# A change to a kernel

A Trainium2 kernel in Tile. Each change is traced through the code before it is run; then its result is given, and at the end why.

## The kernel

This version passes the check below. Parts that the changes do not touch are left out, as marked.

~~~python
from contextlib import ExitStack
import concourse.bass as bass
import concourse.tile as tile
from concourse import mybir
from concourse._compat import with_exitstack
F32 = mybir.dt.float32
BF = mybir.dt.bfloat16
I32 = mybir.dt.int32
AF = mybir.ActivationFunctionType
ALU = mybir.AluOpType
AX = mybir.AxisListType
PSUM = bass.MemoryType.PSUM
DRAM = bass.MemoryType.DRAM
# ... lines 14 to 20 left out
def general_path(ctx: ExitStack, tc: tile.TileContext, x, src, dst, edge_attr,
                              edge_weight, Wq, bq, Wk, bk, Wv, bv, Wo, bo, lam, out):
    nc = tc.nc
    N, F = x.shape
    E = src.shape[0]
    P = 128
    NH = -(-N // P)
    NREST = N - (NH - 1) * P
    NPART, NFIN = 14, 7
# ... lines 30 to 38 left out
    R = 32
    LOG, ATT, DST = 24, 24, 25
    consts = ctx.enter_context(tc.tile_pool(name="consts", bufs=1))
    dram = ctx.enter_context(tc.tile_pool(name="dram", bufs=1, space=DRAM))
# ... lines 43 to 49 left out
    ident_b = consts.tile([P, P], BF, name="ident_b")
    nc.vector.tensor_copy(ident_b, ident)
    ident_hi = consts.tile([P, P], BF, name="ident_hi")
    nc.vector.tensor_scalar(ident_hi, ident, float(P), None, op0=ALU.mult)
    earlier = consts.tile([P, P], F32, name="earlier")
    nc.vector.tensor_scalar(earlier, jp, 0.0, None, op0=ALU.is_lt)
    later = consts.tile([P, P], F32, name="later")
    nc.vector.tensor_scalar(later, jp, 0.0, None, op0=ALU.is_gt)
    slots = consts.tile([P, P], BF, name="slots")
# ... lines 59 to 69 left out
    def node_rows(t, lo, hi):
        return t[lo * P:hi * P, :].rearrange("(h p) f -> p h f", p=P)
    nc.vector.memset(x_sb[:, NH - 1, :], 0.0)
    for lo in range(0, NH, NPART):
        hi = min(lo + NPART, NH - 1)
        nc.sync.dma_start(x_sb[:, lo:hi, :], node_rows(x, lo, hi))
# ... lines 76 to 87 left out
    with tc.tile_pool(name="wload", bufs=2) as wload, \
            tc.tile_pool(name="wps", bufs=2, space=PSUM) as wps:
        for w, to in ((Wq, wqv[:, 0, :]), (Wv, wqv[:, 1, :]), (Wk, wk), (Wo, wo)):
# ... lines 91 to 95 left out
    edges = tc.alloc_tile_pool(name="edges", bufs=1)
# ... lines 97 to 103 left out
    lo_b = edges.tile([P, J + 1], BF, name="lo_b")
    hi_b = edges.tile([P, J + 1], BF, name="hi_b")
    with tc.tile_pool(name="prep", bufs=1) as prep:
# ... lines 107 to 126 left out
    def one_hots(pool, j, nb, p):
        oh_lo = pool.tile([P, B, P], BF, name="oh_lo")
        oh_hi = pool.tile([P, B, NH], BF, name="oh_hi")
# ... lines 130 to 135 left out
    with tc.tile_pool(name="node", bufs=2) as node, \
            tc.tile_pool(name="node_ps", bufs=2, space=PSUM) as node_ps, \
            tc.tile_pool(name="hist", bufs=4) as hist, \
            tc.tile_pool(name="hist_ps", bufs=1, space=PSUM) as hist_ps:
        for lo in range(0, NH, NPART):
            mean = node.tile([P, NPART, 2], F32, name="mean")
            inv = node.tile([P, NPART, 1], F32, name="inv")
            for i in range(NPART):
                stats = node.tile([P, 6], F32, name="stats", bufs=4)
                nc.vector.bn_stats(stats, x_sb[:, lo + i, :])
                nc.vector.bn_aggr(mean[:, i, :], stats)
            nc.scalar.activation(inv, mean[:, :, 1:2], AF.Sqrt, bias=eps)
            nc.vector.reciprocal(inv, inv)
            q_sb = node.tile([P, NPART, F], F32, name="q_sb")
            for i in range(NPART):
                h = node.tile([P, F], F32, name="h", bufs=3)
                nc.vector.tensor_scalar(h, x_sb[:, lo + i, :], mean[:, i, 0:1], inv[:, i, :],
                                        op0=ALU.subtract, op1=ALU.mult)
                h_ps = node_ps.tile([P, P], F32, name="h_ps")
                nc.tensor.transpose(h_ps, h, ident)
                hT = node.tile([P, P], F32, name="hT", bufs=3)
# ... lines 157 to 172 left out
        upto = hist.tile([P, NH], F32, name="upto", bufs=1)
        nc.vector.tensor_tensor_scan(upto, degree, zeros, 0.0, op0=ALU.add, op1=ALU.add)
        before_ps = hist_ps.tile([P, 1], F32, name="before_ps")
        nc.tensor.matmul(before_ps, later, upto[:, NH - 1:NH], start=True, stop=True)
        before = hist.tile([P, 1], F32, name="before", bufs=1)
        nc.vector.tensor_copy(before, before_ps)
        nc.vector.tensor_scalar(end, upto, before, None, op0=ALU.add)
# ... lines 180 to 192 left out
    with tc.tile_pool(name="work", bufs=3) as work, \
            tc.tile_pool(name="tables", bufs=3) as tables, \
            tc.tile_pool(name="edge_ps", bufs=1, space=PSUM) as edge_ps:
        whole = edge_attr[:J * P, :].rearrange("(p j) f -> p j f", p=P)
        table = start
        for j, nb, p in groups:
# ... lines 199 to 204 left out
            for b in range(nb):
                for i, idx in ((0, src_i), (1, dst_i)):
                    nc.gpsimd.indirect_dma_start(
                        out=qq[:p, b, i, :], out_offset=None, in_=q_table,
                        in_offset=bass.IndirectOffsetOnAxis(ap=idx[:p, j + b:j + b + 1], axis=0))
            oh_lo, oh_hi = one_hots(work, j, nb, p)
            loT_ps = edge_ps.tile([P, B, P], BF, name="loT_ps")
# ... lines 212 to 226 left out
            for b in range(nb):
# ... lines 228 to 231 left out
                nc.vector.scalar_tensor_tensor(same[:p, :p], same_ps[:p, b, :p],
                                               dst_f[:p, j + b:j + b + 1], earlier[:p, :p],
                                               op0=ALU.is_equal, op1=ALU.mult,
                                               accum_out=at[:p, 0, b:b + 1])
            for b in range(nb):
                own = work.tile([P, NH], F32, name="own", bufs=2)
                nc.vector.scalar_tensor_tensor(own[:p], slots[:p, :NH], hi_b[:p, j + b:j + b + 1],
                                               first_ps[:p, b, :], op0=ALU.is_equal, op1=ALU.mult,
# ... lines 240 to 257 left out
            nc.vector.tensor_reduce(line[:p, :nb, :LOG],
                                    prod[:p, :nb].rearrange("p b i (h d) -> p b (i h) d", d=DIM),
                                    AX.X, ALU.add)
# ... lines 261 to 263 left out
            for b in range(nb):
                put = nc.gpsimd.indirect_dma_start(
                    out=ordered, out_offset=bass.IndirectOffsetOnAxis(ap=row[:p, b:b + 1], axis=0),
# ... lines 267 to 270 left out
    W = 512
# ... lines 272 to 274 left out
    with tc.tile_pool(name="scan", bufs=2) as scan, \
            tc.tile_pool(name="scan_ps", bufs=2, space=PSUM) as scan_ps, \
            tc.tile_pool(name="back_ps", bufs=2, space=PSUM) as back_ps:
        last_d, last_m, last_den, last_num = None, None, None, None
        for s in range(NS):
            ls = scan.tile([P, 4, C, R], F32, name="ls", bufs=3)
            nc.sync.dma_start(ls.rearrange("p g c r -> p g (c r)"), lists[s])
            for c0 in range(0, C, NB):
# ... lines 283 to 310 left out
                nc.vector.tensor_tensor_scan(m[:, 1:], far, l_ps, m[:, 0:1], op0=ALU.add, op1=ALU.max)
                fall = scan.tile([P, W], F32, name="fall")
                nc.gpsimd.tensor_tensor(fall, m[:, :W], far, op=ALU.add)
# ... lines 314 to 323 left out
                nc.vector.tensor_tensor_scan(den, keep, e, 0.0 if last_den is None else last_den,
                                             op0=ALU.mult, op1=ALU.add)
                nc.vector.tensor_tensor_scan(num, keep, ew, 0.0 if last_num is None else last_num,
                                             op0=ALU.mult, op1=ALU.add)
# ... lines 328 to 338 left out
    with tc.tile_pool(name="ends", bufs=1) as ends, \
            tc.tile_pool(name="fin", bufs=2) as fin, \
            tc.tile_pool(name="fin_ps", bufs=2, space=PSUM) as fin_ps:
# ... lines 342 to 346 left out
        for g in range(4):
# ... lines 348 to 352 left out
            nc.vector.scalar_tensor_tensor(spot[:, g, :], e_g, -1.0, valid[:, g, :], op0=ALU.add,
                                           op1=ALU.mult)
        nc.vector.tensor_scalar(pen, valid, -1.0, FAR, op0=ALU.add, op1=ALU.mult)
        rows = to_rows(ends, spot, [P, 4, NH], "rows")
        for lo in range(0, NH, NFIN):
            st = fin.tile([P, NFIN, 4, 3 * R], F32, name="st", bufs=3)
            for i in range(NFIN):
                for g in range(4):
                    nc.gpsimd.indirect_dma_start(
                        out=st[:, i, g, :], out_offset=None, in_=states,
                        in_offset=bass.IndirectOffsetOnAxis(ap=rows[:, g, lo + i:lo + i + 1], axis=0))
            part = slice(lo, lo + NFIN)
            top = fin.tile([P, NFIN, LOG], F32, name="top")
            for g in range(4):
                m_g = st[:, :, g, 0:LOG]
# ... lines 368 to 374 left out
            for g in range(4):
                w_g = fin.tile([P, NFIN, LOG], F32, name="w_g")
                nc.vector.tensor_sub(w_g, st[:, :, g, 0:LOG], top)
                nc.scalar.activation(w_g, w_g, AF.Exp, scale=SCALE)
                for i in range(2):
                    part_g = st[:, :, g, (i + 1) * R:(i + 1) * R + LOG]
# ... lines 381 to 399 left out
            for i in range(0, NFIN, B):
# ... lines 401 to 412 left out
                nc.vector.scalar_tensor_tensor(o[:, :nb], o[:, :nb], SLOPE, o[:, :nb], op0=ALU.mult,
                                               op1=ALU.max)
                nc.vector.tensor_add(y[:, i:i + nb], o[:, :nb], x_sb[:, lo + i:lo + i + nb, :])
            hi = min(lo + NFIN, NH - 1)
            nc.sync.dma_start(node_rows(out, lo, hi), y[:, :hi - lo, :])
# ... lines 418 to 420 left out
def ordered_path(ctx: ExitStack, tc: tile.TileContext, flag, x, src, dst, edge_attr, edge_weight,
                 Wq, bq, Wk, bk, Wv, bv, Wo, bo, lam, out):
    nc = tc.nc
    N, F = x.shape
    E = src.shape[0]
    P = 128
    NI = -(-N // P)
    NP = P * NI
    BE, JN = 512, 4
    NB = -(-E // BE)
    S = 5
    T = (NB + S - 1) // S
    G = T - 1
# ... lines 434 to 438 left out
    W = 42
    K3 = 3 * W
    H3 = 3 * HEADS
    R = S * H3
    HEAD = 64
    NU, CU = NI // 2, 7
    CH = 2 * CU
    UN = 2 * P
    LAST = N // 2 - (NU - 1) * P
    assert NI % 2 == 0 and NU % CU == 0 and N % 2 == 0 and 96 <= LAST < P
# ... lines 449 to 454 left out
        of = parts_of(u)
        t = -(-(UN * (u + 1) + NEAR - START * of[0]) // RATE)
        return t + 2 if len(of) == 1 and t < T else None
    dram = ctx.enter_context(tc.tile_pool(name="dram", bufs=1, space=DRAM))
    q_table = dram.tile([NP, F], F32, name="q_table")
    q3_table = dram.tile([3 * NP, F], BF, name="q3_table")
    rel_d = dram.tile([NB, BE], BF, name="rel_d")
    far_d = dram.tile([NB * BE + JN], BF, name="far_d")
    sums = [dram.tile([NP, 2, 2 * H3], F32, name=f"sums{i}") for i in range(S)]
    pinned = {}
    def pin(inst):
        engine = str(inst.ins.engine)
        if engine in pinned:
            tc.add_manual_dep(inst.ins, pinned[engine], mybir.DependencyInfo(
                mybir.DependencyClass.NoSync, mybir.DependencyReason.DATA), reason="in order")
        pinned[engine] = inst.ins.name
        return inst
    consts = ctx.enter_context(tc.tile_pool(name="consts", bufs=1))
# ... lines 473 to 475 left out
    pin(nc.vector.tensor_scalar(ident, jp, 0.0, None, op0=ALU.is_equal))
# ... lines 477 to 485 left out
    nc.vector.tensor_reduce(third, threes, AX.X, ALU.add)
    before = consts.tile([P, 1], F32, name="before")
    nc.vector.tensor_scalar(before, third, -1.0, None, op0=ALU.mult)
    ones3 = consts.tile([3, P], BF, name="ones3")
    nc.vector.memset(ones3, 1.0)
    wq, wv, wk, wo = [consts.tile([P, F], F32, name=n) for n in ("wq", "wv", "wk", "wo")]
    b3 = consts.tile([3, 3, F], BF, name="b3")
    bv3, bk3, bo3 = [b3[:, i, None, :].to_broadcast([3, JN, F]) for i in range(3)]
    bq_all = consts.tile([P, F], F32, name="bq_all")
    inv = consts.tile([P, NI], F32, name="inv")
    shift = consts.tile([P, NI], F32, name="shift")
    blank = jp.bitcast(F32)[:, :2 * 2 * H3]
    nc.vector.memset(blank, 0.0)
    src_i = consts.tile([P, NB, JN], I32, name="src_i")
    att_t = consts.tile([P, NB, JN], F32, name="att_t")
    K4 = 1 + S * JN
    shows = consts.tile([K4, JN, S, W], BF, name="shows")
    ends_t = [consts.tile([K4, P], BF, name=f"ends_t{i}") for i in range(2)]
    for to in ends_t:
        nc.vector.memset(to[0:1, :], 1.0)
    bases = consts.tile([1, T, S], I32, name="bases")
    tops = consts.tile([1, T, S], I32, name="tops")
    heads = consts.tile([1, T, S], I32, name="heads")
    LOOK, QQ = 12, 19
    end = S * G
    edges = ctx.enter_context(ExitStack())
    gath = edges.enter_context(tc.tile_pool(name="gath", bufs=QQ))
    load = edges.enter_context(tc.tile_pool(name="load", bufs=2))
    def rows_in(to, t, q):
        top, cut = (RW - 1) * RC, 96
        pin(q.dma_start(to[0:cut, :], t[:cut * RC].rearrange("(r c) -> r c", c=RC)))
        pin(q.dma_start(to[cut:RW - 1, :], t[cut * RC:top].rearrange("(r c) -> r c", c=RC)))
        pin(q.dma_start(to[RW - 1:RW, :E - top], t[None, top:E]))
    qqs, st, eas, behind, base_v = {}, {}, {}, {}, {}
    def block_rows(t):
        lo = t if t < G else t - 1
        return lo, slice(0, S * G) if t < G else slice(1, S * G + 1)
    def fetch(t):
        if t >= T:
            return
        at, part = block_rows(t)
        relb = None
        if t < G:
            relb = load.tile([K3, S, BE], BF, name="relb")
            pin(nc.sync.dma_start(relb, rel_d[part].rearrange("(s b) e -> s b e", b=G)
                                  [None, :, at, :].to_broadcast([K3, S, BE])))
        far = load.tile([R, BE + 1], BF, name="far", bufs=4)
        lo = t * BE
        of = bass.AP(far_d.tensor, far_d.offset + lo, [[G * BE, S], [0, H3], [1, BE + 1]])
        pin(nc.sync.dma_start(far, of))
        _, base_v[t] = nc.values_load_multi_w_load_instructions(
# ... lines 537 to 548 stand in the diff
            pin(nc.sync.dma_start(
                ea, edge_attr[:end * BE, :].rearrange("(s b p j) f -> p s b (j f)", s=S, b=G, p=P)
                [:, :, t, :]))
    def gather(g):
        if g < end:
            qq = gath.tile([P, JN, F], F32, name="qq")
            for j in range(JN):
                rows = pin(nc.gpsimd.indirect_dma_start(
                    out=qq[:, j, :], out_offset=None, in_=q_table,
                    in_offset=bass.IndirectOffsetOnAxis(
                        ap=src_i[:, g % S * G + g // S, j:j + 1], axis=0)))
                if (g - LOOK, j) in behind:
                    tc.add_manual_dep(rows.ins, behind[g - LOOK, j], mybir.DependencyInfo(
                        mybir.DependencyClass.Sync, mybir.DependencyReason.SCHED_ONLY),
                        reason="close behind the products")
            qqs[g] = qq
    few = {}
    def fetch_few():
        few["i"] = consts.tile([EL, 2], I32, name="few_i")
        for i, t in enumerate((src, dst)):
            pin(nc.sync.dma_start(few["i"][:, i:i + 1], t[end * BE:, None]))
    def gather_few():
        rows = gath.tile([P, JN, F], F32, name="qq")[:EL]
        few["q"], few["ea"] = rows[:, 0:2, :], rows[:, 2, :]
        pin(nc.sync.dma_start(few["ea"], edge_attr[end * BE:, :]))
        for i in range(2):
            pin(nc.gpsimd.indirect_dma_start(
                out=few["q"][:, i, :], out_offset=None, in_=q_table,
                in_offset=bass.IndirectOffsetOnAxis(ap=few["i"][:, i:i + 1], axis=0)))
    def units(t, lo, n, c):
        return t[lo * 2 * P:(lo + n) * 2 * P, :].rearrange("(u p k) c -> p u (k c)", p=P, k=2)
    def nodes_in(to, lo, n, q):
        to = to.rearrange("p (u k) f -> p u (k f)", k=2)
        full = min(lo + n, NU - 1) - lo
        if full < n:
            nc.gpsimd.memset(to[96:, full:, :], 0.0)
            pin(q.dma_start(to[:LAST, full, :],
                            x[(NU - 1) * 2 * P:, :].rearrange("(p k) f -> p (k f)", k=2)))
        pin(q.dma_start(to[:, :full, :], units(x, lo, full, F)))
    with tc.tile_pool(name="prep", bufs=1) as prep, \
            tc.tile_pool(name="node", bufs=2) as node, \
            tc.tile_pool(name="prep_ps", bufs=2, space=PSUM) as prep_ps, \
            tc.tile_pool(name="node_ps", bufs=3, space=PSUM) as node_ps:
        lam_sb = prep.tile([RW, 1], F32, name="lam_sb")
        pin(nc.sync.dma_start(lam_sb, lam[None, :].to_broadcast([RW, 1])))
        w_in = prep.tile([P, 4, F], F32, name="w_in")
        pin(nc.sync.dma_start(w_in[:, 0, :], Wq))
# ... lines 596 to 602 left out
        xq = prep.tile([P, NI, F], F32, name="xq")
        LOADS = [0, 2, 4] + list(range(CU, NU + 1, CU))
        for lo, hi in zip(LOADS, LOADS[1:]):
            nodes_in(xq[:, 2 * lo:2 * hi, :], lo, hi - lo, nc.sync)
# ... lines 607 to 637 left out
        def show():
# ... lines 639 to 641 left out
            nc.vector.tensor_scalar(shows, of, 0.0, -1.0, op0=ALU.is_equal, op1=ALU.mult)
# ... lines 643 to 646 left out
        def turn_edges(of, to, which=range(RB)):
# ... lines 648 to 657 left out
        def of_tile():
            return prep.tile([P, RC], BF, name="of", bufs=2)[:RW]
        def edges_0():
# ... lines 661 to 663 left out
            turn_edges(src_f, src_i, [a])
        def edges_1():
            turn_src(3)
            step = got["step"] = prep.tile([RW, RC + 1], F32, name="step", tag="step")
            pin(nc.gpsimd.tensor_sub(step, dst_f[:, 1:], dst_f[:, :RC + 1]))
        def edges_1a():
            turn_src(0)
        def edges_1b():
            turn_src(1)
        def edges_1c():
            turn_src(2)
        def edges_2():
            turn_edges(weight, att_t, (0, 1))
        def edges_2b():
            turn_edges(weight, att_t, (2, 3))
        def edges_3():
            of = got["cuts"] = of_tile()
            pin(nc.gpsimd.tensor_scalar(of, got["step"][:, :RC], 0.0, -FAR, op0=ALU.is_gt, op1=ALU.mult))
            base_c = prep.tile([RW, RB], F32, name="base_c")
            pin(nc.vector.tensor_copy(base_c, dst_f[:, 1:RC + 1:BE]))
            for a in range(RB):
                part = rel[:, a * BE:(a + 1) * BE]
                pin(nc.vector.tensor_scalar(part, part, base_c[:, a:a + 1], 1.0, op0=ALU.subtract,
                                            op1=ALU.add))
            rel_b = got["rel_b"] = of_tile().rearrange("r (a e) -> r a e", a=RB)
            pin(nc.gpsimd.tensor_copy(rel_b.rearrange("r a (j p) -> r a j p", j=JN),
                                      rel.rearrange("r (a p j) -> r a j p", a=RB, j=JN)))
        def edges_4():
            pin(nc.sync.dma_start(far_d[:NB * BE].rearrange("(r c) -> r c", c=RC), got["cuts"]))
            pin(nc.sync.dma_start(far_d[None, NB * BE:], got["cuts"][0:1, 0:JN]))
            pin(nc.sync.dma_start(rel_d.rearrange("(r a) e -> r a e", a=RB), got["rel_b"]))
        def edges_5():
            bad = got["bad"] = prep.tile([RW, 1], F32, name="bad")
            pin(nc.vector.tensor_reduce(bad, got["step"][:, :RC], AX.X, ALU.min))
        def turn_w(i, to):
            w_ps = prep_ps.tile([P, F], F32, name="t_ps")
            pin(nc.tensor.transpose(w_ps, w_in[:, i, :], ident))
            pin(nc.scalar.copy(to, w_ps))
        def turn_ws():
            for i, to in ((1, wv), (2, wk), (3, wo)):
                turn_w(i, to)
        def biases():
            terms = prep.tile([1, 3, 3, F], BF, name="terms", tag="terms")
            rest = prep.tile([1, 3, F], F32, name="rest")
            pin(nc.vector.tensor_copy(terms[:, 0], b_row))
            pin(nc.vector.tensor_sub(rest, b_row, terms[:, 0]))
            pin(nc.vector.tensor_copy(terms[:, 1], rest))
# ... lines 711 to 731 stand in the diff
            pin(nc.scalar.activation(of, sq, AF.Sqrt, bias=eps, scale=1.0 / F))
            pin(nc.vector.reciprocal(of, of))
            pin(nc.vector.scalar_tensor_tensor(shift[:, lo:hi], total, -0.5, of, op0=ALU.mult,
                                               op1=ALU.mult))
        GN = -(-NI // JN)
        hTs = {}
        def tiles_of(g):
# ... lines 739 to 750 stand in the diff
            for b, i in enumerate(tiles_of(g)):
                pin(nc.tensor.transpose(h_ps[:, b, :], xq[:, i, :], ident))
            hT = hTs[g] = node.tile([P, JN, P], F32, name="hT", bufs=2)
            pin(nc.scalar.activation(hT[:, :n], h_ps[:, :n], AF.Relu))
        def nodes_q(g):
            n = len(tiles_of(g))
            q_ps = node_ps.tile([P, JN, F], F32, name="q_ps")
            for b in range(n):
                pin(nc.tensor.matmul(q_ps[:, b, :], hTs[g][:, b, :], wq, start=(b == 0),
                                     stop=(b == n - 1)))
            q = xq[:, g * JN:g * JN + n, :]
            pin(nc.vector.tensor_add(q, q_ps[:, :n], bq_all[:, None, :].to_broadcast([P, n, F])))
            pin(nc.sync.dma_start(units(q_table, g * 2, n // 2, F),
                                  q.rearrange("p (u k) f -> p u (k f)", k=2)))
            del hTs[g]
        q3s = {}
        def terms_q(g):
            if g < GN:
                n = len(tiles_of(g))
                q = xq[:, g * JN:g * JN + n, :]
                q3 = node.tile([P, JN, 3, F], BF, name="q3", bufs=4)
                q3 = q3s[g] = q3[:, :n]
                pin(nc.scalar.copy(q3[:, :, 0, :], q))
                pin(nc.vector.tensor_sub(q, q, q3[:, :, 0, :]))
            if g > 0:
                n = len(tiles_of(g - 1))
                q = xq[:, (g - 1) * JN:(g - 1) * JN + n, :]
                q3 = q3s.pop(g - 1)
                pin(nc.scalar.copy(q3[:, :, 1, :], q))
                pin(nc.vector.tensor_sub(q3[:, :, 2, :], q, q3[:, :, 1, :]))
                lo = (g - 1) * JN * P
# ... lines 782 to 800 stand in the diff
            if 0 <= g + 1 < GN:
# ... lines 802 to 809 stand in the diff
                fetch_edges(0)
                fetch_few()
        for g in range(LOOK):
            gather(g)
        gather_few()
        edges_4()
        for g in range(GN + 1):
            terms_q(g)
            if g == 3:
                fetch(0)
            if g == 2:
                edges_5()
        bad = got["bad"]
        found = prep.tile([1, 8], F32, name="found")
        bad_ps = prep_ps.tile([1, P], F32, name="t_ps")
        pin(nc.tensor.transpose(bad_ps[:, :RW], bad, ident[:RW, :RW]))
        nc.vector.tensor_reduce(found[:, 0:1], bad_ps[:, :RW], AX.X, ALU.min)
        nc.vector.tensor_scalar(found[:, 0:1], found[:, 0:1], 0.0, None, op0=ALU.is_lt)
        base_f = prep.tile([1, T, S], F32, name="base_f", tag="terms")
        pin(nc.vector.tensor_copy(base_f, bases))
        top_f = tops.bitcast(F32)
        pin(nc.vector.tensor_copy(top_f, tops))
        head_f = heads.bitcast(F32)
        pin(nc.vector.tensor_copy(head_f, heads))
        nc.vector.tensor_sub(head_f[:, 1:], head_f[:, 1:], top_f[:, :T - 1])
        nc.vector.tensor_reduce(found[:, 6:7], head_f[:, 1:].rearrange("o t s -> o (t s)"), AX.X, ALU.min)
        nc.vector.tensor_scalar(found[:, 6:7], found[:, 6:7], 0.5, None, op0=ALU.is_lt)
        nc.vector.tensor_sub(top_f, top_f, base_f)
        nc.vector.tensor_reduce(found[:, 1:2], top_f.rearrange("o t s -> o (t s)"), AX.X, ALU.max)
        nc.vector.tensor_scalar(found[:, 1:2], found[:, 1:2], float(W) - 0.5, None, op0=ALU.is_gt)
        halo = prep.tile([1, 8], F32, name="halo")
        nc.vector.tensor_tensor(halo[:, 1:S], base_f[:, 0, 1:S], base_f[:, 1, 1:S], op=ALU.is_equal)
        nc.vector.tensor_reduce(found[:, 2:3], halo[:, 1:S], AX.X, ALU.max)
        nc.vector.tensor_sub(halo[:, 0:S - 2], base_f[:, 1, 2:S], base_f[:, 0, 1:S - 1])
        nc.vector.tensor_scalar(halo[:, 0:S - 2], halo[:, 0:S - 2], float(W) - 0.5, None, op0=ALU.is_lt)
        nc.vector.tensor_reduce(found[:, 3:4], halo[:, 0:S - 2], AX.X, ALU.max)
        far = top_f
        nc.vector.tensor_sub(far, base_f, due)
        nc.vector.tensor_reduce(found[:, 4:5], far, AX.XY, ALU.min)
        nc.vector.tensor_scalar(found[:, 4:5], found[:, 4:5], -float(NEAR), None, op0=ALU.is_lt)
        nc.vector.tensor_reduce(found[:, 5:6], far[:, 0:2], AX.XY, ALU.max)
        nc.vector.tensor_scalar(found[:, 5:6], found[:, 5:6], float(NEAR), None, op0=ALU.is_gt)
        nc.vector.tensor_reduce(found[:, 7:8], found[:, 0:7], AX.X, ALU.max)
        nc.vector.tensor_copy(flag, found[:, 7:8])
    fin = ctx.enter_context(tc.tile_pool(name="fin", bufs=2))
    def unit_in(to, u):
        to = to.rearrange("p k f -> p (k f)")
# ... lines 857 to 870 left out
    class Nodes:
# ... lines 872 to 875 left out
        def load_x(self, to=None):
# ... lines 877 to 879 left out
        def load_sums(self, to=None, more=None):
            self.ab = fin.tile([P, JN, 2, 2 * H3], F32, name="ab", bufs=3) if to is None else to
            for i, u in enumerate(self.of):
                both = slice(2 * i, 2 * i + 2)
                of = parts_of(u)
                def rows(s):
                    return (sums[s][u * UN:(u + 1) * UN].rearrange("(p k) i c -> p k (i c)", p=P))
                pin(nc.sync.dma_start(self.ab[:, both].rearrange("p k i c -> p k (i c)"), rows(of[0])))
                if len(of) > 1:
                    pin(nc.scalar.dma_start(more[:, both].rearrange("p k i c -> p k (i c)"), rows(of[1])))
        def normalize(self, lo, hi):
            if lo == 0 and self.h is None:
                self.h = fin.tile([P, JN, F], F32, name="h", bufs=4)
            for b in range(lo, min(hi, self.n)):
                n = 2 * self.of[b // 2] + b % 2
                pin(nc.scalar.activation(self.h[:, b, :], self.x[:, b, :], AF.Relu,
                                         bias=shift[:, n:n + 1], scale=inv[:, n:n + 1]))
        def scores(self):
            n = self.n
            score = self.score = fin.tile([P, JN, HEADS], F32, name="score")
            scores_of(self.ab[:, :n], score[:, :n])
# ... lines 901 to 940 left out
    for t in range(0, T - 1, 2):
        if len(todo) > 1 and todo[1][0] <= t:
            pairs[t] = Nodes([todo.pop(0)[1], todo.pop(0)[1]])
    rest = [u for _, u in todo] + [u for u in range(NU) if stored_at(u) is None]
    rest = [Nodes(rest[i:i + 2]) for i in range(0, len(rest), 2)]
    with tc.tile_pool(name="work", bufs=2) as work, \
            tc.tile_pool(name="scan", bufs=2) as scan, \
            tc.tile_pool(name="ps", bufs=1, space=PSUM) as ps:
        ks, eTs, qds, q_ps, ohs, lTs = {}, {}, {}, {}, {}, {}
        def one_hots(g):
            if g < end:
                oh = ohs[g] = work.tile([K3, BE], BF, name="oh", bufs=5)
                d = st[g // S]["relb"][:, g % S, :]
                pin(nc.scalar.activation(d, d, AF.Abs, bias=before[:K3]))
# ... lines 955 to 962 left out
        def project(g):
# ... lines 964 to 968 left out
            del eTs[g]
        def spread_q(g):
            s, d = g % S, st[g // S]
            qd_ps = q_ps[g] = ps.tile([P, JN, F], F32, name="qd_ps", bufs=2)
            for j in range(JN):
                pin(nc.tensor.matmul(qd_ps[:, j, :], ohs[g][:, j * P:(j + 1) * P],
                                     d["win"][:, s, :], start=(j == 0), stop=(j == JN - 1)))
            qds[g] = work.tile([P, JN, F], F32, name="qd")
            pin(nc.scalar.copy(qds[g], qd_ps))
            del ohs[g]
        def logits(g):
# ... lines 980 to 986 left out
            pin(nc.vector.tensor_reduce(lTs[t][:, :, s, :],
                                        prod.rearrange("p j i (h d) -> p j (i h) d", d=DIM), AX.X,
                                        ALU.add))
            del ks[g], qds[g], q_ps[g], qqs[g]
        last = {}
        ends_ab = scan.tile([P, len(rest) * JN, 2, 2 * H3], F32, name="ends_ab", bufs=1)
        for i in range(2):
            ends_t.append(scan.tile([K4, P], BF, name=f"ends_t{i + 2}", bufs=1))
# ... lines 995 to 999 left out
        def turn_logits(t):
# ... lines 1001 to 1004 left out
            st[t]["l"] = l_ps.rearrange("r p j -> r (p j)")
            if t == 0:
                l_few = scan.tile([R, HEAD], F32, name="l_few", bufs=1)
                pin(nc.scalar.copy(l_few, st[t]["l"][:, :HEAD]))
                pin(nc.sync.dma_start(l_end[:R - H3, :], l_few[H3:, :]))
        def logits_few():
# ... lines 1011 to 1022 left out
            pin(nc.vector.tensor_reduce(l, prod.rearrange("p i (h d) -> p (i h) d", d=DIM), AX.X,
                                        ALU.add))
# ... lines 1025 to 1029 left out
        def scan_on(t):
            d = st[t]
            n = BE if t < G else HEAD
            u = d["u"] = scan.tile([R, BE], F32, name="u", bufs=3)
            pin(nc.vector.tensor_tensor_scan(u[:, :n], d["far"][:, :n], d["l"] if t < G else l_end,
                                             last.get("u", -FAR), op0=ALU.add, op1=ALU.max))
            last["u"] = u[:, BE - 1:]
            if t > 0:
                head = st[t - 1]["head"] = scan.tile([R, HEAD], F32, name="head")
                pin(nc.vector.tensor_tensor_scan(head[:, ::-1], d["far"][:, HEAD:0:-1],
                                                 u[:, HEAD - 1::-1], -FAR, op0=ALU.add, op1=ALU.max))
        def scan_back(t):
            d = st[t]
            if t < G:
                m = d["m"] = scan.tile([R, BE], F32, name="m")
                pin(nc.vector.tensor_tensor_scan(m[:, ::-1], d["far"][:, BE:0:-1], d["u"][:, ::-1],
                                                 d["head"][:, 0:1], op0=ALU.add, op1=ALU.max))
            else:
                head = st[t - 1]["head"]
                m = d["m"] = scan.tile([R, HEAD], F32, name="m_end", bufs=1)
                pin(nc.vector.tensor_sub(m, head, l_end))
        def turn_max(t):
            d = st[t]
            n, width = (P, BE) if t < G else (HEAD // JN, HEAD)
            m_ps = d["mT"] = small([P, JN, R], "m_ps")
            for j in range(JN):
                pin(nc.tensor.transpose(m_ps[:n, j, :], d["m"][:, j:width:JN], ident[:R, :R]))
        def powers(t):
            d = st[t]
            back = d["back"] = work.tile([P, JN, S, 2, H3], F32, name="back")
            mT = d["mT"].rearrange("p j (s c) -> p j s c", s=S)
            if t < G:
                e = back[:, :, :, 0, :]
                pin(nc.vector.tensor_sub(e, lTs[t], mT))
                pin(nc.scalar.activation(e, e, AF.Exp, scale=SCALE))
                del lTs[t]
            else:
                n = HEAD // JN
                pin(nc.scalar.activation(back[:n, :, :, 0, :], mT[:n], AF.Exp, scale=-SCALE))
        def weigh_powers(t):
            at, part = block_rows(t)
            att = att_t[:, part, :].rearrange("p (s b) j -> p j s b", b=G)[:, :, :, at:at + 1]
            back = st[t]["back"]
            n = P if t < G else HEAD // JN
            pin(nc.vector.tensor_mul(back[:n, :, :, 1, :], back[:n, :, :, 0, :],
                                     att[:n].to_broadcast([n, JN, S, H3])))
        def select(t):
            at, part = block_rows(t)
            ends = ends_t[t % 2 if t < G - 1 else t - G + 3]
            pin(nc.sync.dma_start(ends[1:, :], rel_d[part].rearrange("(s b) (j p) -> s b j p", b=G, j=JN)
                                  [:, at, :, :]))
        def show_ends(t):
            sel = st[t]["sel"] = work.tile([P, JN, S, W], F32, name="sel", bufs=3)
            for i in range(0, JN, 2):
                d = small([P, 2, S, W], "d_ps")
                pin(nc.tensor.matmul(d.rearrange("p j s w -> p (j s w)"), ends_t[t % 2 if t < G - 1 else t - G + 3],
                                     shows[:, i:i + 2].rearrange("k j s w -> k (j s w)"),
                                     start=True, stop=True))
                pin(nc.scalar.activation(sel[:, i:i + 2], d, AF.Abs))
            pin(nc.scalar.activation(sel, sel, AF.Relu, bias=1.0, scale=-1.0))
        trios = [(0, (0, 1, 2)), (S - 3, (1, 2))]
        def to_rows(t):
            d = st[t]
            n = P if t < G else HEAD // JN
            w_ps = small([3 * W, 2, 3, 2 * H3], "w_ps")
            for i, (lo, _) in enumerate(trios):
                for j in range(JN):
                    pin(nc.tensor.matmul(w_ps[:, i].rearrange("p s c -> p (s c)"),
                                         d["sel"][:n, j, lo:lo + 3, :].rearrange("p s w -> p (s w)"),
                                         d["back"][:n, j, lo:lo + 3].rearrange("p s i c -> p (s i c)"),
                                         start=(i == 0 and j == 0), stop=(i == 1 and j == JN - 1)))
# ... lines 1101 to 1119 stand in the diff
                new.project_v(small([P, JN, F], "node_ps"))
            if old and t % 2 == 0 and s == 4:
                old.project_o(small([P, JN, F], "node_ps"))
        def nodes_between(t, s):
# ... lines 1124 to 1136 stand in the diff
                new.weigh(new.held)
            if old and even and s == (1 if t < T else 2):
                old.turn(small([P, JN, P], "node_ps"))
            if old and even and s == 4:
                old.add_x(nc.vector)
            if old and not even and s == 0:
                old.store()
        starts = (0, 1, 3, 4, 6)
        assert len(rest) <= len(starts)
        late, turned = {}, {2: (0, 1), 5: (2, 3), 7: (4,)}
        def halves(n=2):
            return [gath.tile([P, JN, F], F32, name="qq") for _ in range(n)]
        def begin_rest(at):
            if at in turned:
                late.update(zip(turned[at], halves(len(turned[at]))))
            for r, (of, begin) in enumerate(zip(rest, starts)):
                if at == begin:
                    to, of.h = halves()
                    of.load_x(to)
                if at == begin + 2:
                    of.normalize(0, 4)
                if at == begin + 3:
                    of.hT = late[r]
                    of.turn(small([P, JN, P], "node_ps"))
            if at == LOOK - 1:
                for of in rest:
                    of.more = None
                    if any(len(parts_of(u)) > 1 for u in of.of):
                        more = gath.tile([P, JN, F], F32, name="qq").rearrange("p j f -> p (j f)")
                        of.more = more[:, :of.n * 4 * H3].rearrange(
                            "p (k i c) -> p k i c", k=of.n, i=2)
                        pin(nc.gpsimd.memset(of.more, 0.0))
        def hold(of, name):
            of.held = ps.tile([P, JN, F], F32, name=name, bufs=1 if name == "eT_ps" else 2)
            of.product(of.held, bv3, wv)
        products = str(mybir.EngineType.PE)
        fetch_rows(0)
        fetch(1)
        fetch_rows(1)
        one_hots(0)
        turn(0)
        spread_q(0)
        project(0)
        turn(1)
        one_hots(1)
        one_hots(2)
        for g in range(end):
            s, t = g % S, g // S
            nodes_before(t, s)
            gather(g + LOOK)
            if s == 0:
                fetch_edges(t + 1)
            if g + 1 < end:
                spread_q(g + 1)
                behind[g + 1, 0] = pinned[products]
                project(g + 1)
                behind[g + 1, 1] = pinned[products]
            if g + 2 < end:
                turn(g + 2)
                behind[g + 1, 2] = pinned[products]
            logits(g)
            one_hots(g + 3)
            if s == 0:
                if t > 0:
                    turn_logits(t - 1)
                    scan_on(t - 1)
                later(select, t - 2)
            elif s == 1:
                later(scan_back, t - 2)
                if t == 1:
                    logits_few()
            elif s == 2:
                later(turn_max, t - 2)
                later(powers, t - 2)
            elif s == 3:
# ... lines 1212 to 1221 stand in the diff
                elif s == 4:
                    for i in (G - 2, G - 1, G):
                        show_ends(i)
            behind[g + 1, 3] = pinned[products]
            nodes_between(t, s)
            begin_rest(g - (end - LOOK))
            if g < S:
                of = [u for u in range(NU) if g in parts_of(u)]
                pin(nc.scalar.dma_start(
                    sums[g][of[0] * UN:(of[0] + len(of)) * UN].rearrange(
                        "(n p) i c -> p n (i c)", p=P),
# ... lines 1233 to 1239 stand in the diff
        last_pair.project_v(ps.tile([P, JN, F], F32, name="k_ps", bufs=2))
        scan_back(G - 2)
        turn_max(G - 2)
        scan_on(G)
        scan_back(G - 1)
        turn_max(G - 1)
        scan_back(G)
        turn_max(G)
        for t in (G - 2, G - 1, G):
            powers(t)
        for t in (G - 2, G - 1, G):
            weigh_powers(t)
        last_pair.weigh(last_pair.held)
        for t in (G - 2, G - 1, G):
            to_rows(t)
            put_rows(t)
        for r, of in enumerate(rest):
            of.load_sums(ends_ab[:, r * JN:r * JN + of.n], of.more)
        for r, name in ((1, "k_ps"), (2, "qd_ps"), (3, "qd_ps"), (4, "k_ps")):
            hold(rest[r], name)
        last_pair.turn(small([P, JN, P], "node_ps"))
        last_pair.project_o(small([P, JN, F], "node_ps"))
        last_pair.add_x(nc.vector)
        last_pair.store()
        ab = ends_ab[:, :sum(of.n for of in rest)]
        for r, of in enumerate(rest):
            if of.more is not None:
                some = ends_ab[:, r * JN:r * JN + of.n]
                pin(nc.vector.tensor_add(some, some, of.more))
        score = scan.tile([P, len(rest) * JN, HEADS], F32, name="end_score", bufs=1)
        scores_of(ab, score[:, :ab.shape[1]])
        for r, of in enumerate(rest):
            of.score = score[:, r * JN:(r + 1) * JN]
        for r in range(len(rest) + 2):
            if r < len(rest):
                rest[r].weigh(rest[r].held)
            if 0 <= r - 1 < len(rest):
                rest[r - 1].turn(small([P, JN, P], "node_ps"))
            if 0 <= r - 2:
                rest[r - 2].project_o(small([P, JN, F], "node_ps"))
                rest[r - 2].add_x(nc.vector)
                rest[r - 2].store()
@with_exitstack
def kernel_body(ctx: ExitStack, tc: tile.TileContext, x, src, dst, edge_attr,
                              edge_weight, Wq, bq, Wk, bk, Wv, bv, Wo, bo, lam, out):
    nc = tc.nc
    given = (x, src, dst, edge_attr, edge_weight, Wq, bq, Wk, bk, Wv, bv, Wo, bo, lam, out)
# ... lines 1287 to 1295 left out
def kernel(**inputs):
# ... lines 1297 to 1303 left out
    for name in _INS:
        a = _np.ascontiguousarray(inputs[name])
        arrays[f"in_{name}_dram"] = a
        args.append(nc.dram_tensor(f"in_{name}_dram", a.shape, _mybir.dt.from_np(a.dtype), kind="ExternalInput").ap())
    for i, (shape, dtype) in enumerate(_OUTS):
        dt = _mybir.dt.from_np(_np.dtype(dtype))
        args.append(nc.dram_tensor(f"out_{i}_dram", shape, dt, kind="ExternalOutput").ap())
# ... lines 1311 to 1315 left out
~~~

## The check

Each version is built for the chip and then run in the instruction-level simulator with its race detector on. The run must end, and the outputs must be finite and agree with the reference within bounds. A version can fail by a data race, a semaphore race, a deadlock, NaN or inf, wrong values, a read of memory that it has not written, or a refusal by the build. The simulator fills memory that was never written with NaN and refuses most reads of bytes that still belong to an earlier tile. Tile gives a tile its slot at its first write; tiles of one tag take their slots in the order in which the code first writes them, while other ready work may be reordered; a deadlock over slots is found when the kernel is built.

## Change 1, to the kernel above

~~~diff
--- before.py
+++ after.py
@@ -537,12 +537,14 @@
             bases[0:1, t, 0:S], engines=[mybir.EngineType.SP], min_val=0, max_val=N - 1,
             skip_runtime_bounds_check_because="the indices of nodes are below N")
         st[t] = dict(relb=relb, far=far)
-    def fetch_rows(t):
+    def fetch_rows(t, of=range(S)):
         if t >= G:
             return
-        win = st[t]["win"] = load.tile([K3, S, F], BF, name="win")
-        for s in range(S):
-            pin(nc.sync.dma_start(win[:, s, :], q3_table[bass.ds(base_v[t][s] * 3, K3), :]))
+        if 0 in of:
+            st[t]["win"] = load.tile([K3, S, F], BF, name="win")
+        for s in of:
+            pin(nc.sync.dma_start(st[t]["win"][:, s, :],
+                                  q3_table[bass.ds(base_v[t][s] * 3, K3), :]))
     def fetch_edges(t):
         if t < G:
             ea = eas[t] = load.tile([P, S, JN * F], F32, name="ea")
@@ -711,21 +713,32 @@
             pin(nc.vector.tensor_sub(terms[:, 2], rest, terms[:, 1]))
             for i in range(3):
                 pin(nc.sync.dma_start(b3[i:i + 1], terms[:, i]))
-        def statistics(lo, hi):
+        parts = [(0, 4), (4, 8)] + [(lo, min(lo + 8, NI)) for lo in range(8, NI, 8)]
+        waiting = [(lo, hi, i) for lo, hi in parts for i in range(lo, hi)]
+        measured, now = [], {}
+        def measure(n):
+            for lo, hi, i in waiting[:n]:
+                if i == lo:
+                    now["stats"] = node.tile([P, 8, 6], F32, name="stats", bufs=2)
+                pin(nc.vector.bn_stats(now["stats"][:, i - lo, :], xq[:, i, :]))
+                if i == hi - 1:
+                    measured.append(sum_up(lo, hi, now["stats"][:, :hi - lo]))
+            del waiting[:n]
+        def sum_up(lo, hi, stats):
             n = hi - lo
-            stats = node.tile([P, CH, 6], F32, name="stats", bufs=2)[:, :n]
-            for i in range(n):
-                pin(nc.vector.bn_stats(stats[:, i, :], xq[:, lo + i, :]))
-            sums2 = node.tile([P, 2, CH], F32, name="sums2", bufs=4)[:, :, :n]
+            sums2 = node.tile([P, 2, 8], F32, name="sums2", bufs=5)[:, :, :n]
             total, sq = sums2[:, 0], sums2[:, 1]
-            apart = node.tile([P, CH], F32, name="apart", bufs=1)[:, :n]
-            of = nc.vector if lo < 2 * CU else nc.gpsimd
-            pin(of.tensor_add(total, stats[:, :, 1], stats[:, :, 4]))
+            apart = node.tile([P, 8], F32, name="apart", bufs=2)[:, :n]
+            of = nc.vector if lo < 16 else nc.gpsimd
             pin(of.tensor_sub(apart, stats[:, :, 1], stats[:, :, 4]))
             pin(of.tensor_add(sq, stats[:, :, 2], stats[:, :, 5]))
-            pin(of.tensor_mul(apart, apart, apart))
-            pin(of.tensor_scalar(apart, apart, F / 4.0, None, op0=ALU.mult))
+            if lo < 16:
+                pin(of.scalar_tensor_tensor(apart, apart, F / 4.0, apart, op0=ALU.mult, op1=ALU.mult))
+            else:
+                pin(of.tensor_mul(apart, apart, apart))
+                pin(of.tensor_scalar(apart, apart, F / 4.0, None, op0=ALU.mult))
             pin(of.tensor_add(sq, sq, apart))
+            pin(of.tensor_add(total, stats[:, :, 1], stats[:, :, 4]))
             return lo, hi, total, sq
         def scale(lo, hi, total, sq):
             of = inv[:, lo:hi]
@@ -739,12 +752,14 @@
             return range(g * JN, min(NI, (g + 1) * JN))
         def rectify(g):
             for i in tiles_of(g):
-                if i % 4 < 2:
+                aside = nc.gpsimd if 3 <= g < 12 and i % 4 == 3 else \
+                    nc.vector if g >= 12 and i % 4 > 1 else None
+                if aside:
+                    pin(aside.tensor_scalar(xq[:, i, :], xq[:, i, :], inv[:, i:i + 1],
+                                            shift[:, i:i + 1], op0=ALU.mult, op1=ALU.add))
+                else:
                     pin(nc.scalar.activation(xq[:, i, :], xq[:, i, :], AF.Identity,
                                              bias=shift[:, i:i + 1], scale=inv[:, i:i + 1]))
-                else:
-                    pin(nc.vector.tensor_scalar(xq[:, i, :], xq[:, i, :], inv[:, i:i + 1],
-                                                shift[:, i:i + 1], op0=ALU.mult, op1=ALU.add))
         def turn_h(g):
             n = len(tiles_of(g))
             h_ps = node_ps.tile([P, JN, P], F32, name="h_ps")
@@ -782,19 +797,14 @@
                 pin(nc.sync.dma_start(
                     q3_table[3 * lo:3 * (lo + n * P), :].rearrange("(u p k) f -> p u (k f)", p=P, k=6),
                     q3.rearrange("p (u k) t f -> p u (k t f)", k=2)))
-        side = {4: turn_ws, 5: edges_0, 6: biases, 8: edges_1a, 9: edges_1b, 10: edges_1c, 11: edges_1,
-                13: edges_2, 14: edges_2b, 16: edges_3}
+        side = {4: turn_ws, 7: biases, 9: edges_0, 11: edges_1a, 12: edges_1b, 13: edges_1c, 14: edges_1,
+                15: edges_2, 16: edges_2b, 17: edges_3}
         turn_w(0, wq)
-        parts = [(2 * lo, 2 * hi) for lo, hi in zip(LOADS, LOADS[1:])]
-        measured = []
-        def measure(upto):
-            while parts and parts[0][0] < (upto + 1) * JN:
-                measured.append(statistics(*parts.pop(0)))
         def ready(upto):
             while measured and measured[0][0] < (upto + 1) * JN:
                 scale(*measured.pop(0))
-        measure(1)
-        ready(1)
+        measure(8)
+        ready(0)
         for g in range(-2, GN):
             if g + 2 < GN:
                 rectify(g + 2)
@@ -802,8 +812,8 @@
                 turn_h(g + 1)
             if g >= 0:
                 nodes_q(g)
-            ready(g + 4)
-            measure(g + 6 + min(max(g, 0), 6))
+            measure(6)
+            ready(g + 3)
             if g in side:
                 side[g]()
             if g == 9:
@@ -1101,19 +1111,22 @@
             rows = work.tile([3 * W, 2, 3, 2 * H3], F32, name="rows")
             pin(nc.scalar.copy(rows, w_ps))
             d["rows"] = rows
-        def put_rows(t):
+        def put_rows(t, of=range(S)):
             for i, (lo, own) in enumerate(trios):
                 for k in own:
                     s = lo + k
+                    if s not in of:
+                        continue
                     first = 1 if t == 0 and s > 0 else 0
                     upto = 1 if t == T - 1 and s < S - 1 else W
                     pin(nc.sync.dma_start(
                         sums[s][first:NP][bass.ds(base_v[t][s], upto - first), t % 2, :],
                         st[t]["rows"][k * W + first:k * W + upto, i, k, :]))
-            del st[t], base_v[t]
-        def later(f, t):
+            if S - 1 in of:
+                del st[t], base_v[t]
+        def later(f, t, *more):
             if 0 <= t < T:
-                f(t)
+                f(t, *more)
         def nodes_before(t, s):
             new, old = pairs.get(t - t % 2), pairs.get(t - t % 2 - 2)
             if new and t % 2 == 1 and s == 4:
@@ -1124,13 +1137,14 @@
             new, old = pairs.get(t - t % 2), pairs.get(t - t % 2 - 2)
             even = t % 2 == 0
             if new and even and s == 0:
-                new.load_sums()
                 new.load_x()
             if new and even and s == 2:
                 new.normalize(0, 2)
+            if new and even and s == 3:
+                new.load_sums()
+                new.normalize(2, 4)
+            if new and not even and s == 0:
                 new.scores()
-            if new and even and s == 3:
-                new.normalize(2, 4)
             if new and not even and s == 1:
                 new.turn(small([P, JN, P], "node_ps"))
             if new and not even and s == 4:
@@ -1212,10 +1226,12 @@
                 later(show_ends, t - 2)
                 later(weigh_powers, t - 2)
                 fetch(t + 2)
-                fetch_rows(t + 2)
             else:
                 later(to_rows, t - 2)
-                later(put_rows, t - 2)
+            ahead, k = (t + 2, s - 3) if s > 2 else (t + 1, s + 2)
+            if ahead > 1:
+                fetch_rows(ahead, [k])
+            later(put_rows, t - 2 if s == 4 else t - 3, [(s + 1) % S])
             if t == G - 1:
                 if 0 < s < 4:
                     select(G - 3 + s)
@@ -1233,7 +1249,9 @@
                     blank[:, None, :].to_broadcast([P, 2 * len(of), 2 * 2 * H3])))
         leaving, last_pair = pairs[G - 3], pairs[G - 1]
         leaving.store()
+        put_rows(G - 3, range(1, S))
         turn_logits(G - 1)
+        last_pair.scores()
         last_pair.turn(small([P, JN, P], "node_ps"))
         scan_on(G - 1)
         hold(rest[0], "eT_ps")
~~~

### Trace

1. Hunks in order.
   - `fetch_rows(t, of)`: tag "win" in `load` (bufs=2) is written in slices; it reads `base_v[t][s]` and `q3_table`.
   - Statistics: `measure(n)` and `sum_up` replace `statistics`. Tags are "stats" [P,8,6] bufs=2, "sums2" [P,2,8] bufs=5 and "apart" [P,8] bufs=2.
   - `rectify`: new split over ScalarE, GpSimd and VectorE, in place on `xq`.
   - `side`: new keys. `measure(8)`, `ready(0)`, then per trip `measure(6)`, `ready(g + 3)`.
   - `put_rows(t, of)` and `later(f, t, *more)`: DRAM `sums[s]`, tag "rows" (bufs=2), deletion only when S-1 is in `of`.
   - `nodes_between`: `load_sums` moves to even s=3, `scores` to odd s=0.
   - Main loop: one window row fetch and one row put per g.
   - Tail: `put_rows(G - 3, range(1, S))` and `last_pair.scores()`.

2. Sizes. `"(r a) e -> r a e", a=RB` needs NB divisible by RB, and block rows need NB = 5G+1. N and E are not printed. NI must be even with NI/2 divisible by 7. Side key 17 needs GN above 17. Sizes that fit everything are N=12500, E=212500: NI=98, NU=49, GN=25, NB=416, G=83, T=84, end=415, EL=20. These are taken as working numbers.

3. Statistics, first trips. `parts` is (0,4),(4,8),(8,16),...,(88,96),(96,98). `measure(8)` closes parts 0 and 4; `ready(0)` scales lo<4, so part 0.
   - g=-2: `rectify(0)` reads tiles 0..3, scaled. `measure(6)` covers 8..13, `ready(1)` scales part 4.
   - g=-1: `rectify(1)` has tiles 4..7. Measuring 14..19 closes part 8; `ready(2)` scales it.
   - g=0: `rectify(2)` has 8..11. Measuring 20..25 closes part 16; `ready(3)` scales nothing.
   - g=1: `rectify(3)` has 12..15; 26..31 closes part 24; `ready(4)` scales part 16.
   - g=2: `rectify(4)` has 16..19.

   Every tile has its `inv` and `shift` before its rectify.

4. Can "sums2" be held more than five times? A sixth write would wait on a `scale` pinned later on VectorE, which may close a cycle. Parts waiting after each trip:
   - g=5: [40,48].
   - g=7: [48,56] after part 40 is scaled.
   - g=9: 72..80 closes, [48,56,64,72], then part 48 is scaled.
   - g=10: nothing closes, [56,64,72].
   - g=11: tiles 86..91 close part 80, `ready(14)` scales 56, leaving [64,72,80].
   - g=12: tiles 92..97 close parts 88 and 96, giving [64,72,80,88,96].

   That is five tiles in five slots, tight but sufficient. The last access of part 56 (`shift`, reading `total`) was emitted a trip earlier. From g=13 nothing is added. `ready(24)` at g=21 scales part 96, and `rectify(24)` runs at g=22.

5. Slots of "stats": the next part's first `bn_stats` comes after the previous part's `sum_up`, so at most one part is open and a second may be draining on GpSimd. "apart" is written and read inside one `sum_up`. The waits point backwards in emission order only.

6. Arithmetic. VectorE form: `(apart * F/4.0) * apart`, equal to the mul and scale pair. GpSimd keeps the pair for lo>=16. `total` moves to the end of `sum_up`, still before `scale`, its only shown reader. Operands are F32 SBUF on both engines, with all inputs starting at partition 0, so the quadrant warning of the Trainium skill's "VectorE: DVE Perf Modes" is not met.

7. `rectify`. The expression groups as GpSimd for 3<=g<12 and i%4==3, else VectorE for g>=12 and i%4>1, else None. All forms compute x*inv+shift. The GpSimd form reads and writes SBUF only, as "GPSIMD Engine Reference" requires, and every partition stays with its own core. `bn_stats` of tile i precedes it through `inv`, and `nodes_q` overwrites `xq` only after the transpose. The order holds through data.

8. `side`. The order edges_0, 1a, 1b, 1c, 1, 2, 2b, 3 is kept; biases now precedes edges_0. Tag "terms" is shown shared only with `base_f`, after the loop. Keys 4..17 all occur for g up to 24. `edges_3` at 17 precedes `edges_4`, which reads `cuts` and `rel_b`. The body of `edges_0` is left out. `src_i` is complete before `gather(0)`, after the loop.

9. Window fetch. s=3 gives (t+2,[0]), s=4 (t+2,[1]), s=0 (t+1,[2]), s=1 (t+1,[3]), s=2 (t+1,[4]).
   - t=0: s=0..2 are skipped by `ahead > 1`, because `fetch_rows(1)` ran in full. At s=3, `fetch(2)` runs first, then win(2)[0].
   - Slot: win(2) takes win(0)'s. The last reader is `spread_q(4)`, emitted earlier in the same trip g=3.
   - Middle, t=40: win(41)[4] is written at g=202; `spread_q(205)` at g=204 is its tile's first read, and slice 4 is read at g=208.
   - End: ahead=84 or 83 returns by `t >= G`.

   Every slice has a writer before its reader.

10. Row puts. s=4 puts (t-2,[0]) after `to_rows(t - 2)`. s=0..3 put (t-3,[1]),[2],[3],[4].
   - First: t=2, s=4 puts block 0 part 0; t=3, s=0..3 puts the rest and deletes `st[0]`.
   - Last: t=82, s=0..3 finishes block 79; s=4 puts block 80 part 0; the tail puts 1..4 of block 80=G-3.

   Blocks 81..83 use the default. Nothing is omitted or repeated. For each `sums[s]`, block t still comes before t+2, so overwrites of equal parity keep their order; all are tracked DMAs.

11. Is "rows" overrun by the longer hold? rows(t-2) is copied at (t,4) and put until (t+1,3). rows(t-1) is written at (t+1,4). In the tail, rows(81) takes the slot of 79, and rows(82) that of 80, whose puts were already emitted. Two buffers suffice.

12. Does `load_sums` see fewer blocks than before? Before, at (t',0), blocks up to t'-3 were put in full. Now a load at (t',0) would miss parts 2..4 of t'-3, but the load sits at (t',3). In that trip `later(put_rows, ...)` issues part 4 of t'-3 before `nodes_between`. Block t'-2 begins only at s=4. The set is exactly the old one. The Trainium skill's "DMA: Bandwidth & Descriptors" orders two DMAs only by the completion semaphore; Tile supplies that for the overlapping DRAM tile.

13. `scores` at odd s=0 precedes `weigh` at odd s=4. For pairs[82] trip t=83 does not exist, and the tail's `last_pair.scores()` stands before `last_pair.weigh`. `ab` has three buffers and "score" two, with pairs two t apart.

14. SP registers. At `fetch(t+2)` in (t,3), `base_v[t-3][4]` is still needed beside t-2..t+2: 26 values where 25 were live (30 if whole lists are kept by reference). The Trainium skill does not say how many registers there are. This remains a small risk of refusal.

15. Weighing. No access was found to lose its writer or its order. The riskiest new access is `new.load_sums()` at even s=3, closed by the part-4 put issued earlier in that trip. Next is the fifth "sums2" buffer at g=12, exactly enough. What stays open is register pressure and the unseen `edges_0` body. The forecast is a pass.

Verdict before the run: it passes the check (chance of passing: 84 in 100).

### Result

The version passed the check. It also gave the right result on a Trainium2 chip.

## Why change 1 passed

A near version read memory that it had not written, or went out of bounds:

~~~text
RuntimeError: Attempt to read data for sbuf tensor shift_97 (id: 22) accessed memory that's uninitialized
~~~

From that version to this one:

~~~diff
--- before.py
+++ after.py
@@ -813,6 +813,6 @@
             if g >= 0:
                 nodes_q(g)
+            measure(6)
             ready(g + 3)
-            measure(6)
             if g in side:
                 side[g]()
~~~

`shift` and `inv` must be written for a tile before `rectify` reads them, and the tightest place is tiles 8 to 11. `measure(8)` closes parts (0,4) and (4,8). Trip g=-2 measures tiles 8..13 and g=-1 measures 14..19. `sum_up` runs only at `if i == hi - 1`, so part (8,16) enters `measured` in trip g=-1. There `measure(6)` stands before `ready(g + 3)`. So `ready(2)`, whose bound is 12, calls `scale` on that part. Trip g=0 then runs `rectify(2)` on scaled columns.

The near version swaps the two calls. At g=-1 `ready(2)` finds nothing, because only tiles up to 13 were measured; part (8,16) is closed after it. `rectify(2)` at the top of g=0 reads `shift[:, i:i + 1]` for tile 8 before any write. That fits the message on `shift_97`; it names no instruction, so tile 8 as the first bad column is likely, by the count.

The deciding rule comes from the code's emission order and the message: Tile orders the accesses that are emitted, and cannot make a write emitted later feed an earlier read.

The trace in hindsight. The forecast was right. Step 3 decided it: at g=-1 part 8 is closed and then scaled, one trip before `rectify(2)`. It never says that this rests on `measure(6)` preceding `ready(g + 3)`, and step 15 ranks `load_sums` as riskiest instead. The recount of step 4 agrees: 8+6·15=98 tiles are measured after g=12, with parts 64, 72, 80, 88 and 96 waiting in five slots. Step 2's N and E are inferred, not printed; steps 3, 4, 9 and 10 use them. Step 8 rests partly on the left-out body of `edges_0`. The result settles that doubt and the register doubt of step 14 for this build.

To carry over. When a software pipeline's producer is re-cut into fixed-size portions that do not match its groups, count for the first trips which group is complete when the publishing call runs, and whether the consumer's next trip needs it; the order of the two calls within a trip can decide it.
